# A change to a kernel

A Trainium2 kernel in raw Bass. Each change is traced through the code before it is run; then its result is given, and at the end why.

## The inputs

The reference program's inputs, by name, type and shape:

~~~text
L0_attn_hidden_states: float32 [8, 256, 256]
L0_attn_Wq: float32 [256, 256]
L0_attn_Wk: float32 [64, 256]
L0_attn_Wv: float32 [64, 256]
L0_attn_Wo: float32 [256, 256]
L0_ffn_gate_w: float32 [16, 256]
L0_ffn_expert_bias: float32 [16]
L0_ffn_w1: float32 [16, 256, 176]
L0_ffn_w2: float32 [16, 176, 256]
L0_ffn_w3: float32 [16, 256, 176]
L0_ffn_sw1: float32 [256, 352]
L0_ffn_sw2: float32 [352, 256]
L0_ffn_sw3: float32 [256, 352]
L0_c: float32 [8, 256]
L0_wmod: float32 [256, 1536]
~~~

## The kernel

This version passes the check below. Parts that the changes do not touch are left out, as marked.

~~~python
from contextlib import ExitStack
import math
import numpy as np
import concourse.bass as bass
from concourse import mybir
ALU = mybir.AluOpType
ACT = mybir.ActivationFunctionType
AX = mybir.AxisListType
F32 = mybir.dt.float32
F32R = mybir.dt.float32r
BF16 = mybir.dt.bfloat16
U32 = mybir.dt.uint32
I32 = mybir.dt.int32
P = 128
B, S, HID = 8, 256, 256
QT = S // P
NT = B * QT
KC = HID // P
# ... lines 19 to 29 left out
E, INTER, TOPK, G, TOPK_G = 16, 176, 4, 4, 2
EG = E // G
SHARED = 2
NE = E + SHARED
HA = 112
HB = INTER - HA
HW = INTER + HB
FAR = 1e30
W13, W2A, W2B = KC * 2 * INTER, HID, HID
O2A, O2B = W13, W13 + W2A
O13L, O2AL = W13 + W2A + W2B, 2 * W13 + W2A + W2B
RAW = W13 + W2A + W2B
WE = RAW + W13 + W2A
EARLY = 7
ROW = HID + 2 * E
CAP = P + NT * P
# ... lines 46 to 54 stand in the diff
    inv = (1.0 / np.float32(THETA) ** (np.arange(0, D, 2, dtype=np.float32) / np.float32(D))).astype(np.float32)
    freqs = np.arange(S, dtype=np.float32)[:, None] * inv[None, :]
    cos, sin = np.cos(freqs).astype(np.float32), np.sin(freqs).astype(np.float32)
    rope = np.stack([np.concatenate([cos, cos], 1), np.concatenate([-sin, sin], 1)], 1)
    rope = rope.reshape(QT, P, 2, D).transpose(1, 2, 0, 3)
    lower = (np.arange(G)[None, :] < np.arange(G)[:, None]).astype(np.float32)
    key, col = np.arange(P)[:, None], np.arange(SC)[None, :]
    key, query = np.where(col < K1, key + P, key), np.where(col < K1, col + P, col - K1)
    allowed = (key <= query) & (key > query - WINDOW)
    p = np.arange(P)
    wide = lambda x: np.ascontiguousarray(np.broadcast_to(np.asarray(x, np.float32).reshape(1, -1), (P, np.size(x))))
    fill = P * np.arange(E)
    fill[0] = -1
    return {
        "mask": np.where(allowed, 0.0, -1e5).astype(np.float32),
# ... lines 70 to 72 left out
        "small": np.concatenate([
# ... lines 74 to 77 left out
            (TOPK * (np.arange(NT)[None, :] * P + p[:, None])).astype(np.float32),
            (TOPK * NT * P + np.arange(TILES)[None, :] * P + p[:, None]).astype(np.float32),
# ... lines 80 to 85 left out
for _name, _n in (("lower", G * G), ("iota", E), ("base", E), ("fill", E), ("tok", NT), ("spare", TILES), ("row", 1), ("behind", 1), ("rows", 1)):
# ... lines 87 to 98 left out
for _m in range(len(GROUPS) + 1):
    for _step in (ROUTE1 + " " + ROUTE2 if _m <= LAST else TABLES).split():
# ... lines 101 to 104 left out
def build(nc, a, out):
    with ExitStack() as whole:
        def sb(name, shape, dt=F32, ctx=whole):
            return ctx.enter_context(nc.sbuf_tensor(name, shape, dt))
        def sem(name):
            return whole.enter_context(nc.semaphore(name))
        mod_rows = nc.dram_tensor("mod_rows", [B, 4, HID], F32, kind="Internal").ap()
        x1d = nc.dram_tensor("x1d", [NT, P, HID], F32, kind="Internal").ap()
        rows_d = nc.dram_tensor("rows_d", [SLOT_ROWS, ROW], F32, kind="Internal").ap()
        y_d = nc.dram_tensor("y_d", [Y_ROWS, HID], F32, kind="Internal").ap()
        hrow = sb("hrow", [P, NT, ROW])
        gate_t = hrow[:, :, HID:HID + E]
        ident = sb("ident", [P, P])
        slots = sb("slots", [P, NT, TOPK], U32)
        raw = sb("raw", [P, 2, RAW])
        shared = sb("w_shared", [P, SHARED, WE], F32R)
        t = named({
            "row": sb("tab_row", [1, TILES], I32),
            "expert": sb("tab_expert", [1, TILES], I32),
            "spare": sb("tab_spare", [P, TILES], I32),
        })
        r = named({
            "small": sb("small", [P, SMALL_N]), "bias": sb("bias", [P, E]), "before": sb("before", [P, P], BF16),
            "ones": sb("ones", [P, P], BF16), "cum": sb("cum", [P, NT + 1, E], BF16), "slots": slots,
            "worked": sem("r_worked"), "small_in": sem("r_small_in"), "before_set": sem("r_before_set"), "ones_set": sem("r_ones_set"),
            "counted": sem("r_counted"), "placed": sem("r_placed"), "sent": [sem(f"r_sent{b}") for b in range(B)],
        })
        low = sb("w_low", [P, EARLY - SHARED, WE])
        routed = nc.alloc_sbuf_tensor_at("w_routed", [P, E, WE], F32R, offset=address(nc, low))
        w = named({
            "raw": raw, "shared": shared, "routed": routed,
            "raw_in": [sem(f"w_raw_in{j}") for j in range(2)],
            "high": sem("w_high"), "low": sem("w_low"), "low_b": sem("w_low_b"),
        })
        attention(nc, a, mod_rows, x1d, rows_d, hrow, gate_t, ident, w, r)
        sb("w_rest", [P, E - EARLY + SHARED, WE])
        experts(nc, a, out, mod_rows, x1d, rows_d, y_d, hrow, gate_t, t, w, r, ident)
def address(nc, tensor):
    return nc.lookup_mloc(tensor).addr
def home(w, n):
    return w.shared[:, n] if n < SHARED else w.routed[:, n - SHARED]
def load_raw(sp, a, w, n):
    if n >= 2:
        sp.wait_ge(w.low, n - 1)
        sp.wait_ge(w.low_b, n - 1)
    sp.dma_start(w.raw[:, n % 2], a["w_raw"][n]).then_inc(w.raw_in[n % 2], 16)
def split_early(pool, w, n):
    dst, src = home(w, n), w.raw[:, n % 2]
    pool.wait_ge(w.raw_in[n % 2], 16 * (n // 2) + 16)
    pool.tensor_copy(dst[:, 0:RAW], src).then_inc(w.high, 1)
    split_low(pool, w, n)
def split_low(pool, w, n):
    dst, src = home(w, n), w.raw[:, n % 2]
    pool.wait_ge(w.high, n + 1)
    pool.tensor_tensor(dst[:, RAW:WE], src[:, 0:O2B], dst[:, 0:O2B].bitcast(F32), ALU.subtract).then_inc(w.low, 1)
def split_low_b(dve, w, n):
    dst, src = home(w, n), w.raw[:, n % 2]
    dve.wait_ge(w.high, n + 1)
    dve.tensor_tensor(dst[HB:P, O2B:RAW], src[HB:P, O2B:RAW], dst[HB:P, O2B:RAW].bitcast(F32), ALU.subtract).then_inc(w.low_b, 1)
def named(semaphores):
    return type("Semaphores", (), semaphores)
def after(eng, sem, count):
    if not (isinstance(count, int) and count <= 0):
        eng.wait_ge(sem, count)
def attention(nc, a, mod_rows, x1d, rows_d, hrow, gate_t, ident, w, r):
    with ExitStack() as ctx:
        def sb(name, shape, dt=F32):
            return ctx.enter_context(nc.sbuf_tensor(name, shape, dt))
        def sem(name):
            return ctx.enter_context(nc.semaphore(name))
# ... lines 175 to 199 left out
        ht = sb("ht", [P, KC, S])
        hth = sb("hth", [P, KC, S], F32R)
        htl = sb("htl", [P, KC, S], F32R)
# ... lines 203 to 225 left out
        x1 = sb("x1", [P, NT, HID])
        late = sb("late", [P, 4, QT, HID])
        gated, xhat2, scaled2, h2t = (late[:, j] for j in range(4))
# ... lines 229 to 240 left out
        s = named({n: sem(n) for n in (
# ... lines 242 to 246 left out
            "stats2_done mv2_done var2_eps rstd2_done xhat2_done scaled2_done h2_done h2_t h2t_done logits_mm gate_done").split()})
        x_in = [sem(f"x_in{b}") for b in range(B // 2)]
        mod_in = [sem(f"mod_in{p}") for p in range(2)]
# ... lines 250 to 254 left out
        def _(sp):
# ... lines 256 to 260 left out
            def load_mod(b, p):
                if not (isinstance(b, int) and b < 2):
                    sp.wait_ge(s.h2_done, b - 1)
                src = mod_rows[bass.ds(b, 1), 0:3].rearrange("o r h -> o (r h)").to_broadcast([P, 3 * HID])
                sp.dma_start(mod[:, p].rearrange("p r h -> p (r h)"), src).then_inc(mod_in[p], 16)
            load_x(0)
            load_raw(sp, a, w, 0)
            load_raw(sp, a, w, 1)
# ... lines 269 to 280 left out
            sp.dma_start(mod_rows.rearrange("b r h -> b (r h)"), rows.rearrange("b r h -> b (r h)")).then_inc(s.rows_stored, 16)
# ... lines 282 to 284 left out
            def store_x1(b):
                sp.wait_ge(s.x1_done, b + 1)
                sp.dma_start(x1d[b * QT:(b + 1) * QT].rearrange("t p h -> p t h"), x1[:, b * QT:(b + 1) * QT]).then_inc(s.x1_stored, 16)
            load_raw(sp, a, w, 2)
            load_raw(sp, a, w, 3)
            for b in range(2, B):
                if b + 2 < EARLY + 2:
                    load_raw(sp, a, w, b + 2)
# ... lines 293 to 295 left out
            for e in range(E):
                sp.dma_start(rows_d[e * CAP:e * CAP + P], zeros[:]).then_inc(s.heads_zeroed, 16)
# ... lines 298 to 302 left out
        def _(pool):
# ... lines 304 to 311 left out
            def rotate_sin(b):
                pool.wait_ge(s.qkv_done, b + 1)
                after(pool, s.rot_done, b)
                half = D // 2
                for t in range(QT):
                    src = qkv[:, b % 2, t, 0:(H + KV) * D].rearrange("p (g d) -> p g d", d=D)
                    dst = rsin[:, t].rearrange("p (g d) -> p g d", d=D)
                    for lo, frm in ((0, half), (half, 0)):
                        tab = rope[:, 1, t, lo:lo + half].unsqueeze(1).to_broadcast([P, H + KV, half])
                        pool.tensor_tensor(dst[:, :, lo:lo + half], src[:, :, frm:frm + half], tab, ALU.mult).then_inc(s.rsin_done, 1)
# ... lines 322 to 324 left out
            def normed_v(b, p):
                after(pool, s.pv_mm, 2 * b - 2)
                pool.wait_ge(s.rn_done, b + 1)
                for t in range(QT):
                    pool.tensor_tensor(
                        v[:, p, t, :, 0:D], qkv[:, p, t, (H + KV) * D:].rearrange("p (g d) -> p g d", d=D),
                        rn[:, t * NG + H + KV:(t + 1) * NG].unsqueeze(2).to_broadcast([P, KV, D]), ALU.mult).then_inc(s.v_done, 1)
# ... lines 332 to 362 left out
        def _(act):
# ... lines 364 to 366 left out
            act.activation(wqkvh[:], wqkv[:], ACT.Copy).then_inc(s.wqkvh_done, 1)
            act.wait_ge(s.cols_done, 2)
            def modulated(b):
# ... lines 370 to 372 left out
                for c in range(KC):
                    scale, shift = (mod_cols[:, 2 * r + c, bass.ds(b, 1)] for r in (1, 0))
                    act.activation(ht[:, c], tp[:, c], ACT.Identity, scale=scale, bias=shift).then_inc(s.ht_done, 1)
                    act.activation(hth[:, c], tp[:, c], ACT.Identity, scale=scale, bias=shift).then_inc(s.hth_done, 1)
            def copy_qkv(b):
# ... lines 378 to 381 left out
                act.activation(qkv[:, b % 2], qkv_ps[:, :, 0:QKV], ACT.Copy).then_inc(s.qkv_done, 1)
# ... lines 383 to 386 left out
            def copy_qkt(b, p):
                after(act, s.scores_mm, 2 * b - 2)
                act.wait_ge(s.k_t, b + 1)
                act.activation(kt[:, p].rearrange("p g q -> p (g q)"), qkv_ps[:, 0, :], ACT.Copy).then_inc(s.kt_done, 1)
                act.wait_ge(s.q_t, b + 1)
                act.activation(qt[:, p], tp[:], ACT.Copy).then_inc(s.qt_done, 1)
            def copy_counted(m):
# ... lines 394 to 396 left out
                act.activation(placed[:, 0:n], pv[:, QT * E:(QT + n) * E].rearrange("p (t e) -> p t e", e=E), ACT.Copy).then_inc(r.placed, 1)
# ... lines 398 to 409 left out
            def step(b, ahead, lead, here, lag):
                if ahead:
                    modulated(b + 2)
                if b == -2:
                    act.activation(mask[:], mask_f[:], ACT.Copy).then_inc(s.mask_set, 1)
                    act.activation(ident_b[:], ident[:], ACT.Copy).then_inc(s.mask_set, 1)
                    act.wait_ge(s.wo_in, 32)
                    act.activation(woh[:], wo[:], ACT.Copy).then_inc(s.woh_done, 1)
                    act.wait_ge(r.small_in, 48)
                    act.activation(r.before[:], before_f[:], ACT.Copy).then_inc(r.before_set, 1)
# ... lines 420 to 423 left out
                if lag:
                    act.wait_ge(s.attn_t, b)
                    after(act, s.wo_mm, b - 1)
                    act.activation(oth[:], tp[:], ACT.Copy).then_inc(s.oth_done, 1)
# ... lines 428 to 431 left out
                if b == -1:
                    act.wait_ge(s.rows_mm, 1)
                    act.activation(rows.rearrange("b r h -> b (r h)")[:, 0:512], sc_ps[0:B, 0, :], ACT.Copy).then_inc(s.rows_copied, 1)
                    act.activation(rows.rearrange("b r h -> b (r h)")[:, 512:1024], sc_ps[0:B, 1, :], ACT.Copy).then_inc(s.rows_copied, 1)
# ... lines 436 to 442 left out
                if lag:
                    act.wait_ge(s.h2_t, b)
                    after(act, s.logits_mm, b - 1)
                    act.activation(h2t, tp[:], ACT.Copy).then_inc(s.h2t_done, 1)
# ... lines 447 to 453 left out
        def _(dve):
# ... lines 455 to 458 left out
            dve.tensor_scalar(ct_tanh[:], ct_tanh[:], 0.5, 0.5, ALU.mult, ALU.add).then_inc(s.consts_set, 1)
            dve.wait_ge(s.consts_set, 1)
            dve.tensor_tensor(ct_silu[:], ct_tanh[:], ct[:], ALU.mult).then_inc(s.ct_silu_done, 1)
# ... lines 462 to 464 left out
            dve.tensor_scalar(mod_cols[:, 2:4], cols[:, 2:4], 1.0, None, ALU.add).then_inc(s.cols_done, 1)
            def layernorm1_stats(b):
# ... lines 467 to 481 left out
                dve.tensor_scalar(veps[:], mv[:, :, 1], LN_EPS, None, ALU.add).then_inc(s.var_eps, 1)
            def layernorm1_apply(b):
                after(dve, s.xhat_t, b)
                dve.wait_ge(s.rstd_done, b + 1)
                for t in range(QT):
                    dve.tensor_scalar(xhat[:, t], x1[:, bass.ds(b * 2 + t, 1)].rearrange("p o h -> p (o h)"), mv[:, t, 0:1], rstd[:, t:t + 1],
                                      ALU.subtract, ALU.mult).then_inc(s.xhat_done, 1)
            def rotate_cos(b):
                dve.wait_ge(s.qkv_done, b + 1)
                for t in range(QT):
                    tab = rope[:, 0, t].unsqueeze(1).to_broadcast([P, H + KV, D])
                    dve.tensor_tensor(rcos[:, t].rearrange("p (g d) -> p g d", d=D), qkv[:, b % 2, t, 0:(H + KV) * D].rearrange("p (g d) -> p g d", d=D),
                                      tab, ALU.mult).then_inc(s.rcos_done, 1)
            def centre(b):
# ... lines 496 to 498 left out
                dve.tensor_tensor(qkv[:, b % 2, :, 0:(H + KV) * D], rcos[:], rsin[:], ALU.add).then_inc(s.rot_done, 1)
                dve.wait_ge(s.rot_done, b + 1)
                dve.tensor_reduce(sums[:], groups, AX.X, ALU.add).then_inc(s.sums_done, 1)
                dve.wait_ge(s.sums_done, b + 1)
                dve.scalar_tensor_tensor(out=groups, in0=sums[:].unsqueeze(2).to_broadcast([P, QT * NG, D]), scalar=-1.0 / D, in1=groups,
                                         op0=ALU.mult, op1=ALU.add).then_inc(s.centered, 1)
            def mean_square(b):
                dve.wait_ge(s.squared, b + 1)
                dve.tensor_reduce(sumsq[:], squares[:].rearrange("p t (g d) -> p (t g) d", d=D), AX.X, ALU.add).then_inc(s.sumsq_done, 1)
                dve.wait_ge(s.sumsq_done, b + 1)
                dve.tensor_scalar(meansq[:], sumsq[:], 1.0 / D, QK_EPS, ALU.mult, ALU.add).then_inc(s.rn_eps, 1)
            def normed_q(b):
                dve.wait_ge(s.rn_done, b + 1)
                after(dve, s.q_t, b)
                dve.tensor_tensor(qn[:].rearrange("p t (g d) -> p t g d", d=D), qkv[:, b % 2, :, 0:H * D].rearrange("p t (g d) -> p t g d", d=D),
                                  rn[:].rearrange("p (t g) -> p t g", g=NG)[:, :, 0:H].unsqueeze(3).to_broadcast([P, QT, H, D]),
                                  ALU.mult).then_inc(s.q_done, 1)
            def normed_k(b):
                after(dve, s.k_t, b)
                for t in range(QT):
                    for c in range(KV):
                        dve.tensor_scalar(kn[:, t, c], qkv[:, b % 2, t, (H + c) * D:(H + c + 1) * D].unsqueeze(1).to_broadcast([P, REP, D]),
                                          rn[:, t * NG + H + c:t * NG + H + c + 1], None, ALU.mult).then_inc(s.k_done, 1)
            def normalise(b, g):
# ... lines 523 to 530 left out
                dve.tensor_tensor(attn[:, :, g * REP * D:(g + 1) * REP * D].rearrange("p t (h d) -> p t h d", d=D), o[:, :, :, 0:D],
                                  rden[:].unsqueeze(3).to_broadcast([P, QT, REP, D]), ALU.mult).then_inc(s.attn_done, 1)
            def residual(b, p):
# ... lines 534 to 539 left out
                dve.tensor_tensor(x1_b, gated, x1_b, ALU.add).then_inc(s.x1_done, 1)
            def layernorm2(b):
# ... lines 542 to 550 left out
                dve.tensor_scalar(veps2[:], mv2[:, :, 1], LN_EPS, None, ALU.add).then_inc(s.var2_eps, 1)
            def normed2(b):
                after(dve, s.scaled2_done, b)
                dve.wait_ge(s.rstd2_done, b + 1)
                for t in range(QT):
                    dve.tensor_scalar(xhat2[:, t], x1[:, bass.ds(b * 2 + t, 1)].rearrange("p o h -> p (o h)"), mv2[:, t, 0:1], rstd2[:, t:t + 1],
                                      ALU.subtract, ALU.mult).then_inc(s.xhat2_done, 1)
            def modulate(b, p):
                dve.wait_ge(s.xhat2_done, (b + 1) * QT)
                dve.tensor_tensor(scaled2, xhat2, mod[:, p, 2:3].to_broadcast([P, QT, HID]), ALU.mult).then_inc(s.scaled2_done, 1)
                dve.wait_ge(s.scaled2_done, b + 1)
                dve.tensor_tensor(hrow[:, b * QT:(b + 1) * QT, 0:HID], scaled2, mod[:, p, 1:2].to_broadcast([P, QT, HID]), ALU.add).then_inc(s.h2_done, 1)
            def split_h(b):
# ... lines 564 to 566 left out
                dve.tensor_tensor(htl[:], ht[:], hth[:].bitcast(F32), ALU.subtract).then_inc(s.htl_done, 1)
            def step(b, ahead, lead, here, lag):
# ... lines 569 to 595 left out
                if b == -1:
                    dve.wait_ge(s.rows_copied, 2)
                    dve.tensor_scalar(rows[:, 2], rows[:, 2], 1.0, None, ALU.add).then_inc(s.rows_done, 1)
                    gates = rows[:, 0:4:3]
                    dve.tensor_scalar(rows_neg, gates, -1.0, None, ALU.mult).then_inc(s.rows_neg_done, 1)
# ... lines 601 to 604 left out
                    dve.tensor_scalar(rows_sign, rows_sign, 2.0, -1.0, ALU.mult, ALU.add).then_inc(s.rows_sign_done, 1)
                    dve.wait_ge(s.rows_neg_done, 2)
                    dve.wait_ge(s.rows_sign_done, 2)
                    dve.scalar_tensor_tensor(out=gates, in0=rows_neg, scalar=0.25, in1=rows_sign, op0=ALU.max, op1=ALU.mult).then_inc(s.rows_done, 1)
# ... lines 609 to 635 left out
        def _(pe):
# ... lines 637 to 663 left out
            def project(b):
# ... lines 665 to 671 left out
                for t in range(QT):
                    mm = split3(qkv_ps[:, t, 0:QKV], [hth[:, c, t * P:(t + 1) * P] for c in range(KC)], [htl[:, c, t * P:(t + 1) * P] for c in range(KC)],
                                [wqkvh[:, c] for c in range(KC)], [wqkvl[:, c] for c in range(KC)])
                mm.then_inc(s.qkv_mm, 1)
            def turn_qk(b):
# ... lines 677 to 686 left out
                after(pe, s.oth_done, b - 1)
                after(pe, s.otl_done, b - 1)
# ... lines 689 to 711 left out
            def weigh(b, p, g):
# ... lines 713 to 717 left out
                if g == 0:
# ... lines 719 to 721 left out
                    after(pe, s.gate_done, b - 1)
# ... lines 723 to 726 left out
                pe.matmul(o[:, 0], masked[:], v[:, p, 1, g].unsqueeze(1).to_broadcast([P, REP, D + 1]), start=True, stop=False, skip_group_check=True)
# ... lines 728 to 733 left out
            def step(b, ahead, lead, here, lag):
# ... lines 735 to 743 left out
                if lag:
# ... lines 745 to 748 left out
                    else:
                        pe.wait_ge(s.qt_done, min(b + 1, B))
                        after(pe, s.h2t_done, b - 1)
# ... lines 752 to 757 left out
                if lag:
# ... lines 759 to 762 left out
                    after(pe, s.gated_done, b - 1)
# ... lines 764 to 780 left out
                if lag:
# ... lines 782 to 786 left out
                    for t in range(QT):
                        for c in range(KC):
                            mm = pe.transpose(tp[:, c, t * P:(t + 1) * P], hrow[:, (b - 1) * QT + t, c * P:(c + 1) * P], ident[:])
# ... lines 790 to 802 left out
def scratch(alloc, n):
    return named({
# ... lines 805 to 807 left out
        "idxf": alloc("idxf", [P, n, TOPK], F32), "onehot": alloc("onehot", [P, n, TOPK, E], F32), "picked": alloc("picked", [P, n, E], F32),
        "pick": alloc("pick", [P, n, E], BF16), "wsel": alloc("wsel", [P, n, E], F32), "wsum": alloc("wsum", [P, n], F32),
        "id2": alloc("id2", [P, n, E], F32), "id3": alloc("id3", [P, n, E], F32), "place": alloc("place", [P, n, E], F32),
        "place_k": alloc("place_k", [P, n, TOPK, E], F32), "slot_f": alloc("slot_f", [P, n, TOPK], F32),
# ... lines 812 to 814 left out
def choose(dve, r, g, hrow, m):
# ... lines 816 to 819 left out
    gate_t = hrow[:, here, HID:HID + E]
    n_gate = [P, n, G, G]
    dve.wait_ge(r.small_in, 48)
    dve.tensor_scalar(g.sig[:, 0:n], gate_t, 0.5, 0.5, ALU.mult, ALU.add).then_inc(r.worked, 1)
    dve.wait_ge(r.worked, at("sig"))
    dve.tensor_tensor(g.biased[:, 0:n], g.sig[:, 0:n], r.bias[:].unsqueeze(1).to_broadcast([P, n, E]), ALU.add).then_inc(r.worked, 1)
# ... lines 826 to 828 left out
    other, own = g.gmax[:, 0:n].unsqueeze(2).to_broadcast(n_gate), g.gmax[:, 0:n].unsqueeze(3).to_broadcast(n_gate)
# ... lines 830 to 833 left out
    dve.tensor_tensor(g.g_eq[:, 0:n], g.g_eq[:, 0:n], lower.unsqueeze(1).to_broadcast(n_gate), ALU.mult).then_inc(r.worked, 1)
    dve.wait_ge(r.worked, at("geqm"))
    dve.tensor_tensor(g.g_gt[:, 0:n], g.g_gt[:, 0:n], g.g_eq[:, 0:n], ALU.add).then_inc(r.worked, 1)
    dve.wait_ge(r.worked, at("ggt", 2))
    dve.tensor_reduce(g.rank[:, 0:n], g.g_gt[:, 0:n], AX.X, ALU.add).then_inc(r.worked, 1)
    dve.wait_ge(r.worked, at("rank"))
    dve.tensor_scalar(g.gfar[:, 0:n], g.rank[:, 0:n], float(TOPK_G), -FAR, ALU.is_ge, ALU.mult).then_inc(r.worked, 1)
    dve.tensor_scalar(g.rank[:, 0:n], g.rank[:, 0:n], float(TOPK_G), None, ALU.is_lt).then_inc(r.worked, 1)
    dve.wait_ge(r.worked, at("gfar", 2))
    spread = lambda x: x[:, 0:n].unsqueeze(3).to_broadcast([P, n, G, EG])
    b4 = g.biased[:, 0:n].rearrange("p t (g k) -> p t g k", g=G)
    dve.tensor_tensor(b4, b4, spread(g.rank), ALU.mult).then_inc(r.worked, 1)
    dve.wait_ge(r.worked, at("maskg"))
    dve.tensor_tensor(b4, b4, spread(g.gfar), ALU.add).then_inc(r.worked, 1)
# ... lines 848 to 854 left out
    dve.tensor_copy(g.idxf[:, 0:n], g.idx[:, 0:n, 0:TOPK]).then_inc(r.worked, 1)
    dve.wait_ge(r.worked, at("idxf"))
    n_hot = [P, n, TOPK, E]
    dve.tensor_tensor(g.onehot[:, 0:n], c("iota").unsqueeze(1).unsqueeze(1).to_broadcast(n_hot), g.idxf[:, 0:n].unsqueeze(3).to_broadcast(n_hot), ALU.is_equal).then_inc(r.worked, 1)
    dve.wait_ge(r.worked, at("onehot"))
    dve.tensor_reduce(g.picked[:, 0:n], g.onehot[:, 0:n].rearrange("p t k e -> p t e k"), AX.X, ALU.add).then_inc(r.worked, 1)
    dve.wait_ge(r.worked, at("picked"))
    dve.tensor_copy(g.pick[:, 0:n], g.picked[:, 0:n]).then_inc(r.worked, 1)
    for t in range(n):
        dve.tensor_tensor(r.cum[:, t0 + t + 1], r.cum[:, t0 + t], g.picked[:, t], ALU.add).then_inc(r.worked, 1)
        dve.wait_ge(r.worked, at("cum", t + 1))
    dve.tensor_tensor(g.wsel[:, 0:n], g.picked[:, 0:n], g.sig[:, 0:n], ALU.mult).then_inc(r.worked, 1)
    dve.wait_ge(r.worked, at("wsel"))
    dve.tensor_reduce(g.wsum[:, 0:n], g.wsel[:, 0:n], AX.X, ALU.add).then_inc(r.worked, 1)
# ... lines 869 to 871 left out
    dve.tensor_tensor(gate_t, g.wsel[:, 0:n], g.wsum[:, 0:n].unsqueeze(2).to_broadcast([P, n, E]), ALU.mult).then_inc(r.worked, 1)
    dve.scalar_tensor_tensor(out=g.id2[:, 0:n], in0=g.onehot[:, 0:n, 2], scalar=2.0, in1=g.onehot[:, 0:n, 1], op0=ALU.mult, op1=ALU.add).then_inc(r.worked, 1)
    dve.wait_ge(r.worked, at("id2"))
    dve.scalar_tensor_tensor(out=g.id3[:, 0:n], in0=g.onehot[:, 0:n, 3], scalar=3.0, in1=g.id2[:, 0:n], op0=ALU.mult, op1=ALU.add).then_inc(r.worked, 1)
    dve.wait_ge(r.worked, at("id3"))
    dve.tensor_tensor(hrow[:, here, HID + E:ROW].bitcast(I32), g.id3[:, 0:n], c("tok")[:, here].unsqueeze(2).to_broadcast([P, n, E]), ALU.add).then_inc(r.worked, 1)
# ... lines 878 to 884 left out
def place_rows(dve, r, g, counted, m):
    t0, n = GROUPS[m]
    at = lambda name: WORKED[name, 1, m]
    dve.tensor_tensor(g.place[:, 0:n], counted[:, 0:n], constant(r, "base").unsqueeze(1).to_broadcast([P, n, E]), ALU.add).then_inc(r.worked, 1)
    dve.wait_ge(r.worked, at("place"))
    dve.tensor_tensor(g.place_k[:, 0:n], g.onehot[:, 0:n], g.place[:, 0:n].unsqueeze(2).to_broadcast([P, n, TOPK, E]), ALU.mult).then_inc(r.worked, 1)
    dve.wait_ge(r.worked, at("place_k"))
    dve.tensor_reduce(g.slot_f[:, 0:n], g.place_k[:, 0:n], AX.X, ALU.add).then_inc(r.worked, 1)
    dve.wait_ge(r.worked, at("slot_f"))
    dve.tensor_copy(r.slots[:, t0:t0 + n], g.slot_f[:, 0:n]).then_inc(r.worked, 1)
def send_rows(pool, r, rows_d, hrow, t):
    m = max(m for m in range(len(GROUPS)) if GROUPS[m][0] <= t)
    pool.wait_ge(r.worked, WORKED["slots", 1, m])
    for k in range(TOPK):
        pool.indirect_dma_start(rows_d, bass.IndirectOffsetOnAxis(ap=r.slots[:, t, k:k + 1], axis=0), hrow[:, t], None).then_inc(r.sent[t // QT], 16)
def experts(nc, a, out, mod_rows, x1d, rows_d, y_d, hrow, gate_t, tab, w, r, ident):
    with ExitStack() as ctx:
        def sb(name, shape, dt=F32):
            return ctx.enter_context(nc.sbuf_tensor(name, shape, dt))
        def sem(name):
            return ctx.enter_context(nc.semaphore(name))
        XR, YR, XB, HB3 = 6, 3, 3, 2
        xin = sb("xin", [P, XR, ROW])
        xh = sb("f_xh", [P, XB, KC, P], F32R)
        xl = sb("f_xl", [P, XB, KC, P], F32R)
        silu = sb("silu", [P, 2, INTER])
        hid = sb("hid", [P, HB3, HW])
        hth = sb("f_hth", [P, 2, 2, P], F32R)
        htl = sb("f_htl", [P, 2, 2, P], F32R)
        yout = sb("yout", [P, YR, HID])
        to = sb("to", [P, TILES], I32)
        taken = [address(nc, xin)]
        def within(name, shape, dt):
            at = taken[0]
            taken[0] += (math.prod(shape[1:]) * (2 if dt == BF16 else 4) + 31) // 32 * 32
            assert taken[0] <= address(nc, xin) + 4 * XR * ROW
            return nc.alloc_sbuf_tensor_at("l_" + name, shape, dt, offset=at)
        g = scratch(within, QT)
        upto = within("upto", [P, E, E], F32)
        count = within("count", [P, E], F32)
        filled = within("filled", [P, E, E], F32)
        tiles = within("tiles", [P, E], F32)
        origin = within("origin", [P, E], F32)
        upto_end = within("upto_end", [P, E, E], F32)
        end = within("end", [P, E], F32)
        past = within("past", [P, E + 1], F32)
        mine = within("mine", [P, E], F32)
        own_row = within("own_row", [P, E], F32)
        own_e = within("own_e", [P, E], F32)
# ... lines 934 to 941 stand in the diff
        totals = route_ps[:, QT * E:(QT + 1) * E]
        spread_ps = route_ps[:, P:P + 2 * TILES].rearrange("p (j i) -> p j i", j=2)
        xt_ps = ctx.enter_context(nc.psum_tensor("xt_ps", [P, KC, P], F32))
# ... lines 945 to 965 stand in the diff
        def starts(u):
# ... lines 967 to 1026 stand in the diff
                act.wait_ge(s.xt, j + 1)
                if j >= XB:
                    act.wait_ge(s.up, last[j - XB] + 1)
                act.activation(xh[:, j % XB], xt_ps[:], ACT.Copy).then_inc(s.xh, 1)
            def gate(u):
                act.wait_ge(s.up, u + 1)
                after(act, s.hid, u - 1)
                act.activation(silu[:, u % 2], up[:, u % 2, 0:INTER], ACT.Silu).then_inc(s.silu, 1)
            def high(u):
                act.wait_ge(s.ht, u + 1)
                after(act, s.down, u - 1)
                act.activation(hth[:, u % 2].rearrange("p c q -> p (c q)"), ht_ps[:, u % 2, 0:2 * P], ACT.Copy).then_inc(s.hth, 1)
            def evacuate(j):
                kind, t = jobs[j]
                act.wait_ge(s.down, last[j] + 1)
                if kind == "shared":
                    act.wait_ge(r.sent[t // QT], 16 * TOPK * QT)
                    act.activation(hrow[:, t, 0:HID], y_ps[:, j % 2, 0:HID], ACT.Copy).then_inc(s.evac, 1)
                else:
                    if t >= YR:
                        act.wait_ge(y_sent[t % YR], 16 * (t // YR))
                    act.activation(yout[:, t % YR], y_ps[:, j % 2, 0:HID], ACT.Copy).then_inc(s.evac, 1)
            def split_high(n):
                act.wait_ge(w.raw_in[n % 2], 16 * (n // 2) + 16)
                act.activation(home(w, n)[:, 0:RAW], w.raw[:, n % 2], ACT.Copy).then_inc(w.high, 1)
            def step(u):
                for n in range(EARLY, NE):
                    if u == HIGH_AT[n]:
# ... lines 1055 to 1067 stand in the diff
                dve.wait_ge(s.xh, j + 1)
                dve.tensor_tensor(xl[:, j % XB], xt_ps[:], xh[:, j % XB].bitcast(F32), ALU.subtract).then_inc(s.xl, 1)
            def target(i):
                e = nc.values_load(tab.expert[0:1, i:i + 1], engines=[mybir.EngineType.DVE], min_val=0, max_val=E - 1,
                                   skip_runtime_bounds_check_because="held to E - 1 when worked out")
                ids = xin[:, i % XR, bass.ds(e + (HID + E), 1)].bitcast(I32)
                dve.tensor_tensor(to[:, i:i + 1], ids, tab.spare[:, i:i + 1], ALU.bitwise_or).then_inc(s.to, 1)
                return xin[:, i % XR, bass.ds(e + HID, 1)]
            def hidden(u):
                j, _ = units[u]
                kind, i = jobs[j]
                if kind == "routed":
                    dve.wait_ge(x_in[i % XR], 16 * (i // XR) + 16)
                    weight = target(i)
                dve.wait_ge(s.silu, u + 1)
                after(dve, s.ht, u - 1)
                for to_cols, cols, done in ((slice(INTER, HW), slice(HA, INTER), s.dup), (slice(0, INTER), slice(0, INTER), s.hid)):
                    y = up[:, u % 2, INTER + cols.start:INTER + cols.stop]
                    if kind == "routed":
                        dve.scalar_tensor_tensor(out=hid[:, u % HB3, to_cols], in0=silu[:, u % 2, cols], scalar=weight, in1=y,
                                                 op0=ALU.mult, op1=ALU.mult).then_inc(done, 1)
                    else:
                        dve.tensor_tensor(hid[:, u % HB3, to_cols], silu[:, u % 2, cols], y, ALU.mult).then_inc(done, 1)
            def low(u):
                dve.wait_ge(s.hth, u + 1)
# ... lines 1093 to 1114 stand in the diff
                dve.memset(past[:, 0:1], 1.0).then_inc(r.worked, 1)
                n_e = [P, E, E]
                dve.tensor_tensor(upto[:], c("iota").unsqueeze(1).to_broadcast(n_e), c("iota").unsqueeze(2).to_broadcast(n_e), ALU.is_le).then_inc(r.worked, 1)
                dve.tensor_copy(count[:], totals).then_inc(r.worked, 1)
                dve.wait_ge(r.worked, at("count"))
                dve.tensor_tensor(filled[:], count[:].unsqueeze(2).to_broadcast(n_e), c("fill").unsqueeze(1).to_broadcast(n_e), ALU.is_gt).then_inc(r.worked, 1)
                dve.wait_ge(r.worked, at("filled"))
                dve.tensor_reduce(tiles[:], filled[:], AX.X, ALU.add).then_inc(r.worked, 1)
                dve.tensor_tensor(origin[:], count[:], c("base"), ALU.add).then_inc(r.worked, 1)
                dve.wait_ge(r.worked, at("tiles"))
                dve.tensor_tensor(upto_end[:], tiles[:].unsqueeze(1).to_broadcast(n_e), upto[:], ALU.mult).then_inc(r.worked, 1)
                dve.wait_ge(r.worked, at("upto_end"))
                dve.tensor_reduce(end[:], upto_end[:], AX.X, ALU.add).then_inc(r.worked, 1)
                dve.wait_ge(r.worked, at("end"))
                dve.tensor_scalar(past[:, 1:E + 1], end[:], c("row"), None, ALU.is_le).then_inc(r.worked, 1)
                dve.scalar_tensor_tensor(out=origin[:], in0=end[:], scalar=-float(P), in1=origin[:], op0=ALU.mult, op1=ALU.add).then_inc(r.worked, 1)
# ... lines 1131 to 1133 left out
                dve.scalar_tensor_tensor(out=own_row[:], in0=origin[:], scalar=c("rows"), in1=mine[:], op0=ALU.add, op1=ALU.mult).then_inc(r.worked, 1)
                dve.tensor_tensor(own_e[:], mine[:], c("iota"), ALU.mult).then_inc(r.worked, 1)
                dve.wait_ge(r.worked, at("own_e"))
                dve.tensor_reduce(cols[:, 0:1], own_row[:], AX.X, ALU.add).then_inc(r.worked, 1)
                dve.tensor_reduce(cols[:, 1:2], own_e[:], AX.X, ALU.add).then_inc(r.worked, 1)
            def tables():
                dve.wait_ge(s.spread, 1)
                dve.tensor_copy(tab.row[:], spread_ps[0:1, 0]).then_inc(r.worked, 1)
                dve.tensor_copy(tab.expert[:], spread_ps[0:1, 1]).then_inc(r.worked, 1)
                dve.tensor_copy(first_row[:], spread_ps[:, 0]).then_inc(r.worked, 1)
                dve.wait_ge(r.worked, at("tables", 3))
                dve.scalar_tensor_tensor(out=first_row[:], in0=spread_ps[:, 1], scalar=float(CAP), in1=first_row[:], op0=ALU.mult, op1=ALU.subtract).then_inc(r.worked, 1)
                dve.wait_ge(r.worked, at("pad"))
                dve.scalar_tensor_tensor(out=tab.spare[:], in0=first_row[:], scalar=c("behind"), in1=c("spare"), op0=ALU.is_gt, op1=ALU.mult).then_inc(r.worked, 1)
            choose(dve, r, g, hrow, LAST)
            def step(u):
                if starts(u + 2):
# ... lines 1151 to 1159 stand in the diff
                    place_rows(dve, r, g, counted, LAST)
                if u == -1:
                    count_tiles()
                if 0 <= u < N:
                    hidden(u)
                if u == 0:
# ... lines 1166 to 1176 stand in the diff
            def load_expert(u):
                kind, i = jobs[units[u][0]]
                if kind == "routed":
                    held[u] = nc.values_load(tab.expert[0:1, i:i + 1], engines=[mybir.EngineType.PE], min_val=0, max_val=E - 1,
                                             skip_runtime_bounds_check_because="held to E - 1 when worked out")
            def weights(u):
                j, e = units[u]
                kind, i = jobs[j]
                if kind == "shared":
                    return lambda rows, lo, hi: w.shared[0:rows, e, lo:hi]
                return lambda rows, lo, hi: w.routed[0:rows, bass.ds(held[u], 1), lo:hi].rearrange("p o n -> p (o n)")
            def turn_x(j):
                kind, i = jobs[j]
                if kind == "shared":
                    src = hrow[:, i]
                else:
                    pe.wait_ge(x_in[i % XR], 16 * (i // XR) + 16)
                    src = xin[:, i % XR]
                after(pe, s.xl, j)
                for c in range(KC):
                    mm = pe.transpose(xt_ps[:, c], src[:, c * P:(c + 1) * P], ident[:])
                mm.then_inc(s.xt, 1)
            def up_mm(u):
                j, _ = units[u]
                at = weights(u)
                pe.wait_ge(s.xl, j + 1)
                after(pe, s.hid, u - 1)
                if jobs[j][0] == "routed":
                    n = min(jobs[j][1], E - 1) + SHARED + 1
                    if n > EARLY:
                        pe.wait_ge(w.low, n)
                        pe.wait_ge(w.low_b, n)
                o = up[:, u % 2, 0:2 * INTER]
                for c in range(KC):
                    wh, wl = at(P, c * 2 * INTER, (c + 1) * 2 * INTER), at(P, O13L + c * 2 * INTER, O13L + (c + 1) * 2 * INTER)
                    pe.matmul(o, xh[:, j % XB, c], wh, start=(c == 0), stop=False)
                    pe.matmul(o, xl[:, j % XB, c], wh, start=False, stop=False)
                    mm = pe.matmul(o, xh[:, j % XB, c], wl, start=False, stop=(c == KC - 1))
                mm.then_inc(s.up, 1)
            def turn(u):
                pe.wait_ge(s.dup, u + 1)
                pe.wait_ge(s.hid, u + 1)
                after(pe, s.htl, u - 1)
                pe.transpose(ht_ps[:, u % 2, 0:P], hid[:, u % HB3, 0:P], ident[:])
                pe.transpose(ht_ps[:, u % 2, P:2 * P], hid[:, u % HB3, HA:HW], ident[:]).then_inc(s.ht, 1)
            def down_mm(u):
                j, e = units[u]
                at = weights(u)
                q = u % 2
# ... lines 1226 to 1235 stand in the diff
                pe.matmul(o, hth[0:HA, q, 0], at(HA, O2AL, WE), start=False, stop=False)
                pe.matmul(o, hth[:, q, 1], at(P, O2B, RAW), start=False, stop=False)
                pe.matmul(o, htl[:, q, 1], at(P, O2B, RAW), start=False, stop=end).then_inc(s.down, 1)
            def step(u):
                if starts(u + 2):
                    turn_x(units[u + 2][0])
                if 0 <= u < N:
                    up_mm(u)
                if u == -2:
                    count_before(pe, r, g, counted, LAST)
                    pe.wait_ge(r.worked, WORKED["cum", QT, LAST])
                    pe.matmul(totals, r.ones[:], r.cum[:, NT], start=True, stop=True).then_inc(r.counted, 1)
                if u == 0:
                    pe.wait_ge(r.worked, WORKED["cols", 2, LAST + 1])
                    for j in range(2):
                        mm = pe.matmul(spread_ps[:, j], cols[0:TILES, j:j + 1].to_broadcast([TILES, P]), ident[0:TILES, 0:TILES], start=True, stop=True)
                    mm.then_inc(s.spread, 1)
# ... lines 1253 to 1259 left out
def lay_out(i):
# ... lines 1261 to 1267 left out
    w13 = np.concatenate([w1, w3], 2).reshape(NE, KC, P, 2 * INTER).transpose(0, 2, 1, 3).reshape(NE, P, W13)
    w2a = np.concatenate([w2[:, 0:HA], np.zeros((NE, P - HA, HID), np.float32)], 1)
# ... lines 1270 to 1282 left out
def kernel(**inputs):
# ... lines 1284 to 1291 left out
    out = nc.dram_tensor("out", (NT, P, HID), F32, kind="ExternalOutput").ap()
# ... lines 1293 to 1295 left out
~~~

## The check

Each version is built for the chip and then run in the instruction-level simulator with its race detector on. The run must end, and the outputs must be finite and agree with the reference within bounds. A version can fail by a data race, a semaphore race, a deadlock, NaN or inf, wrong values, a read of memory that it has not written, or a refusal by the build. The simulator fills memory that was never written with NaN and refuses most reads of bytes that still belong to an earlier tile.

## Change 1, to the kernel above

~~~diff
--- before.py
+++ after.py
@@ -46,9 +46,10 @@
 TILES = TOPK * NT + E
 SLOT_ROWS = E * CAP
 Y_ROWS = TOPK * NT * P + TILES * P
-FIRST = 8
-HIGH_AT = {7: -2, 8: 0, 9: 3, 10: 15, 11: 17, 12: 19, 13: 21, 14: 23, 15: 25, 16: 27, 17: 29}
-LOW_DVE = (11, 13, 15, 17)
+FIRST = NT
+HIGH_AT = {7: -2, 8: 0, 9: 4, 10: 9, 11: 12, 12: 16, 13: 19, 14: 21, 15: 24, 16: 26, 17: 28}
+BY_POOL = (1, 4, 6, 9, 11, 14)
+BY_DVE = tuple(t for t in range(NT) if t not in BY_POOL)
 K1, K0, SC = 128, 192, 320
 PC = 384
 def constants():
@@ -934,8 +935,8 @@
         cols = within("cols", [P, 2], F32)
         first_row = within("first_row", [P, TILES], F32)
         yt = nc.alloc_sbuf_tensor_at("yt", [P, NT, TOPK * HID], F32, offset=address(nc, w.routed))
-        x1t = nc.alloc_sbuf_tensor_at("x1t", [P, NT, HID], F32, offset=address(nc, w.routed) + 4 * NT * TOPK * HID)
         gb = w.raw[:].rearrange("p a n -> p (a n)")[:, 0:B * HID].rearrange("p (b h) -> p b h", b=B)
+        x1t = w.raw[:].rearrange("p a n -> p (a n)")[:, B * HID:(B + 1) * HID]
         up = ctx.enter_context(nc.psum_tensor("up", [P, 2, 512], F32))
         route_ps = ctx.enter_context(nc.psum_tensor("route_ps", [P, 512], F32))
         counted = route_ps[:, 0:QT * E].rearrange("p (t e) -> p t e", e=E)
@@ -945,21 +946,20 @@
         ht_ps = ctx.enter_context(nc.psum_tensor("ht_ps", [P, 2, 512], F32))
         y_ps = ctx.enter_context(nc.psum_tensor("y_ps", [P, 2, 512], F32))
         s = named({n: sem("f_" + n) for n in (
-            "xt xh xl up silu hid dup ht hth htl down evac to summed stored added1 added2 gated spread").split()})
+            "xt xh xl up silu hid dup ht hth htl down evac to spread scaled based "
+            "p_pairs p_summed p_gated p_stored odd pairs gated stored").split()})
         x_in = [sem(f"f_x_in{j}") for j in range(XR)]
         y_sent = [sem(f"f_y_sent{j}") for j in range(YR)]
         yt_in = [sem(f"f_yt_in{t}") for t in range(NT)]
-        x1_in = [sem(f"f_x1_in{j}") for j in range(4)]
+        x1_in = sem("f_x1_in")
         gb_in, out_sent = sem("f_gb_in"), sem("f_out_sent")
-        jobs = [("shared", t) for t in range(FIRST)] + [("routed", i) for i in range(TILES)] + [("shared", t) for t in range(FIRST, NT)]
+        jobs = [("shared", t) for t in range(FIRST)] + [("routed", i) for i in range(TILES)]
         units = [(j, e) for j, (kind, _) in enumerate(jobs) for e in range(SHARED if kind == "shared" else 1)]
         first = [units.index((j, 0)) for j in range(len(jobs))]
         last = [first[j] + (SHARED if jobs[j][0] == "shared" else 1) - 1 for j in range(len(jobs))]
         N = len(units)
-        both = [(t, t + FIRST) for t in range(FIRST)]
-        finals = [t for pair in both for t in pair]
-        routed_before = lambda j: max(0, min(j - FIRST, TILES))
         block = ctx.enter_context(nc.Block())
+        base_at = {8 + 4 * t: t for t in range(NT)}
         def stream(step, lag):
             for u in range(-2, N + lag):
                 step(u)
@@ -967,60 +967,68 @@
             return 0 <= u < N and units[u][1] == 0
         def ends(u):
             return 0 <= u < N and last[units[u][0]] == u
-        def store(sp, c):
-            sp.wait_ge(s.stored, c + 1)
-            sp.dma_start(out[finals[c]], x1t[:, finals[c]]).then_inc(out_sent, 16)
         @block.sync
         def _(sp):
-            for n in range(EARLY + 2, EARLY + 3):
+            for n in range(EARLY + 2, NE):
                 load_raw(sp, a, w, n)
             for b in range(B):
                 sp.wait_ge(r.sent[b], 16 * TOPK * QT)
             sp.wait_ge(r.worked, WORKED["masks", 1, LAST + 1])
             for i in range(TILES):
-                if i == 0:
-                    load_raw(sp, a, w, EARLY + 3)
-                if i >= XR - 2 and i % 2 == 0 and EARLY + 4 + (i - XR + 2) // 2 < NE:
-                    load_raw(sp, a, w, EARLY + 4 + (i - XR + 2) // 2)
                 if i >= XR:
                     sp.wait_ge(s.hid, first[FIRST + i - XR] + 1)
                 row = nc.values_load(tab.row[0:1, i:i + 1], engines=[mybir.EngineType.SP], min_val=0, max_val=SLOT_ROWS - P,
                                      skip_runtime_bounds_check_because="sums of tiles stay inside the rows")
                 sp.dma_start(xin[:, i % XR], rows_d[bass.ds(row, P)]).then_inc(x_in[i % XR], 16)
-            sp.wait_ge(w.low_b, NE)
-            for b in range(B):
-                sp.dma_start(gb[:, b], mod_rows[b:b + 1, 3].to_broadcast([P, HID])).then_inc(gb_in, 16)
+                if i == XR:
+                    sp.wait_ge(w.low, NE)
+                    sp.wait_ge(w.low_b, NE)
+                    for b in range(B):
+                        sp.dma_start(gb[:, b], mod_rows[b:b + 1, 3].to_broadcast([P, HID])).then_inc(gb_in, 16)
+                if i in base_at:
+                    t = base_at[i]
+                    after(sp, s.based, t)
+                    sp.dma_start(x1t, x1d[t]).then_inc(x1_in, 16)
             for j in range(YR):
                 sp.wait_ge(y_sent[j], 16 * len(range(j, TILES, YR)))
-            for c, t in enumerate(finals):
+            for t in range(NT):
                 rows = y_d[t * P * TOPK:(t + 1) * P * TOPK].rearrange("(p k) h -> p (k h)", k=TOPK)
                 sp.dma_start(yt[:, t], rows).then_inc(yt_in[t], 16)
-                if t % 4 == 0:
-                    sp.dma_start(x1t[:, t:t + 4], x1d[t:t + 4].rearrange("t p h -> p t h")).then_inc(x1_in[t // 4], 16)
-            for c in range(NT):
-                store(sp, c)
+            for t in range(NT):
+                if t in BY_POOL:
+                    sp.wait_ge(s.p_stored, BY_POOL.index(t) + 1)
+                else:
+                    sp.wait_ge(s.stored, BY_DVE.index(t) + 1)
+                sp.dma_start(out[t], yt[:, t, 0:HID]).then_inc(out_sent, 16)
             sp.wait_ge(out_sent, 16 * NT)
         @block.gpsimd
         def _(pool):
-            split_low(pool, w, EARLY)
-            for t in range(12, NT):
-                send_rows(pool, r, rows_d, hrow, t)
-            for n in range(EARLY + 1, LOW_DVE[0]):
+            for n in range(EARLY, NE):
                 split_low(pool, w, n)
+                if 12 + n - EARLY < NT:
+                    send_rows(pool, r, rows_d, hrow, 12 + n - EARLY)
+            pool.wait_ge(gb_in, 16 * B)
             for i in range(TILES):
-                n = LOW_DVE[0] + i // 2
-                if i % 2 == 0 and n < NE and n not in LOW_DVE:
-                    pool.wait_ge(w.low, n)
-                    split_low(pool, w, n)
                 pool.wait_ge(s.evac, FIRST + i + 1)
                 pool.wait_ge(s.to, i + 1)
                 pool.indirect_dma_start(y_d, bass.IndirectOffsetOnAxis(ap=to[:, i:i + 1], axis=0), yout[:, i % YR], None)\
                     .then_inc(y_sent[i % YR], 16)
-            for c, t in enumerate(finals):
+                if i - 2 in base_at:
+                    t = base_at[i - 2]
+                    shared_t = hrow[:, t, 0:HID]
+                    pool.tensor_tensor(shared_t, shared_t, gb[:, t // QT], ALU.mult).then_inc(s.scaled, 1)
+                    pool.wait_ge(s.scaled, t + 1)
+                    pool.wait_ge(x1_in, 16 * (t + 1))
+                    pool.tensor_tensor(shared_t, shared_t, x1t, ALU.add).then_inc(s.based, 1)
+            for c, t in enumerate(BY_POOL):
                 pool.wait_ge(yt_in[t], 16)
-                pool.tensor_tensor(yt[:, t, 0:2 * HID], yt[:, t, 0:2 * HID], yt[:, t, 2 * HID:4 * HID], ALU.add).then_inc(s.added1, 1)
-                pool.wait_ge(s.added1, c + 1)
-                pool.tensor_tensor(yt[:, t, 0:HID], yt[:, t, 0:HID], yt[:, t, HID:2 * HID], ALU.add).then_inc(s.added2, 1)
+                pool.tensor_tensor(yt[:, t, 0:2 * HID], yt[:, t, 0:2 * HID], yt[:, t, 2 * HID:4 * HID], ALU.add).then_inc(s.p_pairs, 1)
+                pool.wait_ge(s.p_pairs, c + 1)
+                pool.tensor_tensor(yt[:, t, 0:HID], yt[:, t, 0:HID], yt[:, t, HID:2 * HID], ALU.add).then_inc(s.p_summed, 1)
+                pool.wait_ge(s.p_summed, c + 1)
+                pool.tensor_tensor(yt[:, t, 0:HID], yt[:, t, 0:HID], gb[:, t // QT], ALU.mult).then_inc(s.p_gated, 1)
+                pool.wait_ge(s.p_gated, c + 1)
+                pool.tensor_tensor(yt[:, t, 0:HID], yt[:, t, 0:HID], hrow[:, t, 0:HID], ALU.add).then_inc(s.p_stored, 1)
         @block.scalar
         def _(act):
             def high_x(j):
@@ -1055,13 +1063,18 @@
                         split_high(n)
                 if starts(u + 2):
                     high_x(units[u + 2][0])
-                if ends(u - 4) and units[u - 4][0] < FIRST + TILES:
+                if ends(u - 4):
                     evacuate(units[u - 4][0])
                 if 0 <= u < N:
                     gate(u)
                 if 0 <= u - 2 < N:
                     high(u - 2)
             stream(step, 4)
+            for c, t in enumerate(BY_DVE):
+                act.wait_ge(yt_in[t], 16)
+                if c >= 2:
+                    act.wait_ge(s.stored, c - 1)
+                act.activation(up[:, c % 2, 0:HID], yt[:, t, 0:HID], ACT.Copy).then_inc(s.odd, 1)
         @block.vector
         def _(dve):
             def low_x(j):
@@ -1093,22 +1106,18 @@
                 dve.tensor_tensor(htl[:, u % 2].rearrange("p c q -> p (c q)"), ht_ps[:, u % 2, 0:2 * P],
                                   hth[:, u % 2].rearrange("p c q -> p (c q)").bitcast(F32), ALU.subtract).then_inc(s.htl, 1)
             def combine(c):
-                t = finals[c]
-                dve.wait_ge(s.added2, c + 1)
-                total = yt[:, t, 0:HID]
-                if t < FIRST:
-                    dve.wait_ge(s.evac, FIRST)
-                    dve.tensor_tensor(total, total, hrow[:, t, 0:HID], ALU.add).then_inc(s.summed, 1)
-                else:
-                    j = TILES + t
-                    dve.wait_ge(s.down, last[j] + 1)
-                    dve.tensor_tensor(total, y_ps[:, j % 2, 0:HID], total, ALU.add).then_inc(s.summed, 1)
-                dve.wait_ge(s.summed, c + 1)
+                t = BY_DVE[c]
+                total = up[:, c % 2, 0:HID]
+                dve.wait_ge(s.odd, c + 1)
+                for k in range(1, TOPK):
+                    after(dve, s.pairs, c * (TOPK - 1) + k - 1)
+                    dve.tensor_tensor(total, total, yt[:, t, k * HID:(k + 1) * HID], ALU.add).then_inc(s.pairs, 1)
+                dve.wait_ge(s.pairs, (c + 1) * (TOPK - 1))
                 dve.wait_ge(gb_in, 16 * B)
-                dve.tensor_tensor(yt[:, t, HID:2 * HID], total, gb[:, t // QT], ALU.mult).then_inc(s.gated, 1)
+                dve.tensor_tensor(total, total, gb[:, t // QT], ALU.mult).then_inc(s.gated, 1)
                 dve.wait_ge(s.gated, c + 1)
-                dve.wait_ge(x1_in[t // 4], 16)
-                dve.tensor_tensor(x1t[:, t], yt[:, t, HID:2 * HID], x1t[:, t], ALU.add).then_inc(s.stored, 1)
+                dve.wait_ge(s.based, NT)
+                dve.tensor_tensor(yt[:, t, 0:HID], total, hrow[:, t, 0:HID], ALU.add).then_inc(s.stored, 1)
             at = lambda name, n=1: WORKED[name, n, LAST + 1]
             c = lambda name: constant(r, name)
             def count_tiles():
@@ -1151,9 +1160,6 @@
                     low_x(units[u + 2][0])
                 for n in range(EARLY, NE):
                     if u == HIGH_AT[n] + 1:
-                        if n in LOW_DVE:
-                            after(dve, w.low, n)
-                            split_low(dve, w, n)
                         split_low_b(dve, w, n)
                 if u == -2:
                     dve.wait_ge(r.counted, LAST + 1)
@@ -1166,11 +1172,9 @@
                     tables()
                 if 0 <= u - 2 < N:
                     low(u - 2)
-                if ends(u - 4) and units[u - 4][0] >= FIRST + TILES:
-                    c = (units[u - 4][0] - FIRST - TILES) * 2
-                    combine(c)
-                    combine(c + 1)
             stream(step, 4)
+            for c in range(len(BY_DVE)):
+                combine(c)
         @block.tensor
         def _(pe):
             held = {}
@@ -1226,10 +1230,7 @@
                 pe.wait_ge(s.htl, u + 1)
                 begin, end = first[j] == u, last[j] == u
                 if begin and j >= 2:
-                    if j - 2 < FIRST + TILES:
-                        pe.wait_ge(s.evac, j - 1)
-                    else:
-                        pe.wait_ge(s.summed, (j - 2 - FIRST - TILES) * 2 + 2)
+                    pe.wait_ge(s.evac, j - 1)
                 o = y_ps[:, j % 2, 0:HID]
                 pe.matmul(o, hth[0:HA, q, 0], at(HA, O2A, O2B), start=begin, stop=False)
                 pe.matmul(o, htl[0:HA, q, 0], at(HA, O2A, O2B), start=False, stop=False)
~~~

### Trace

1. The diff, in order.
 - Constants: `FIRST` goes from 8 to `NT` = 16, `HIGH_AT` is re-timed, `LOW_DVE` goes, and `BY_POOL` and `BY_DVE` arrive.
 - Overlays: `x1t` moves from behind `yt` into `raw`, columns 2048 to 2303, and shrinks to one tile.
 - Semaphores: `scaled based p_pairs p_summed p_gated p_stored odd pairs` are new, `summed added1 added2` go, and `x1_in` becomes a single semaphore.
 - Jobs: 16 shared then 80 routed. `base_at = {8 + 4*t: t}`.
 - SP: raw loads move to the front, `gb` loads come at i == 6, base loads at i = 8, 12, ..., 68, and the output comes from `yt`.
 - Pool: `split_low` for all remaining experts, a `gb_in` wait, scaling and basing of `hrow` in the tile loop, and a tail for six tiles.
 - Act: evacuates every job; its tail copies `yt` into `up`.
 - DVE: `combine` moves to a tail and accumulates in `up`. PE: `down_mm` always waits on `s.evac`.

2. Units. Shared jobs give 32 units and routed jobs 80, so N = 112. Routed tile i is unit 32 + i and job 16 + i. `Y_ROWS` and `TILES` = 4*16+16 = 80 are unchanged.

3. Weights. Can the earlier `load_raw` calls hang? `load_raw(17)` waits for `w.low` and `w.low_b` at 16, which is n = 15 finished: high at u = 24, low_b at u = 25. Act needs raw 17 at u = 28. Act, DVE and Pool need no routed row before that. `split_low(n)` needs only `w.high` at n+1. Routed expert 15 waits for `w.low` at 18, and n = 17 is split at u = 28 and 29. This closes.

4. Sends. `send_rows` for 12 to 15 follow n = 7 to 10, and the last needs `HIGH_AT[10]` = 9. `evacuate` of shared tile 12 comes at u = 25+4 = 29 and waits for `r.sent[6]`, fed by n = 7 and 8. Tile 14 comes at u = 33, fed by n = 9 and 10. This closes.

5. Overlay in `raw`. One partition has 2*1216 = 2432 floats; `gb` takes 0 to 2047 and `x1t` 2048 to 2303, inside it. SP writes them only after `sp.wait_ge(w.low, NE)` and `sp.wait_ge(w.low_b, NE)`, when all raw readers are done (each `split_low` itself waited for `w.high`). First base load is at i = 8, after the wait at i = 6. This closes.

6. `gb_in` on Pool. Pool waits for 128 before sending tile 0. SP issues `gb` after loading tile 6, which waits `s.hid` at `first[16]+1` = 33. Unit 32's hid needs no Pool send; `yout` has three slots, so Act first waits on `y_sent` at tile 3. No cycle here.

7. Pool's basing operands are fp32 SBUF, legal for GpSimd. The Trainium skill's GPSIMD page says that consecutive Pool instructions are no barrier between its cores; the code waits on `s.scaled` between the two. `s.evac` at 27 when i = 10 covers all 16 shared evacuations, so `hrow[:, t]` is final. The data are sound if these lines are reached.

8. The SP-Pool handshake: can SP's wait on `s.based` block the row loads that Pool's progress needs? In SP's loop, after the row load of tile i: `after(sp, s.based, t)`.
 - i = 8, t = 0: count 0, no wait; `x1t` is loaded.
 - i = 12, t = 1: SP waits for `s.based` ≥ 1, with tiles 0 to 12 loaded.
 The first `based` increment is on Pool at `i - 2 in base_at`, which is i = 10, after `pool.wait_ge(s.evac, FIRST + i + 1)`, i.e. 27. That is the evacuation of job 26, tile 10.

9. When does Act evacuate tile 10? `ends(u - 4)` gives u = 42+4 = 46. In the same `step`, before it, stands `if starts(u + 2): high_x(units[u + 2][0])`. At u = 46 that is unit 48, tile 16. In general evacuating tile k follows `high_x` for tile k+6, on Act's own in-order stream.

10. `high_x(j)` holds `act.wait_ge(s.xt, j + 1)`. `s.xt` is raised by PE's `turn_x(j)`, which for a routed tile runs `pe.wait_ge(x_in[i % XR], 16 * (i // XR) + 16)`. For tile 13 this is `x_in[1]` ≥ 48, needing the loads of tiles 1, 7 and 13. SP stands at i = 12, so only 32 has come. PE stops at step u = 43, and Act stops at u = 43 in `high_x` of tile 13, before evacuating tile 7.

11. The state then: `s.evac` = 16 + 7 = 23 (tiles 0 to 6). Pool in i = 7 waits for 24, so it never reaches i = 10, and `s.based` stays 0. SP waits for `s.based` ≥ 1, Pool for `s.evac`, Act for `s.xt`, PE for `x_in[1]`, which SP alone raises. Could another line raise any of these? `s.based` has one increment, on Pool; `x_in` has one, on SP after the blocking line; `s.evac` is raised only in `evacuate`. The cycle is closed. Timing does not matter, as every link is a program-order wait.

12. Does the gap rescue itself? SP is allowed tile 12 while Pool needs Act's lookahead to tile 16, so a shortage of four tiles is fixed by the constants 8, 4, 2 and 6. No.

13. Remaining places, briefly. The Act and DVE tails alternate the two banks of `up`; slot reuse waits on `s.stored` at c - 1, and each add waits on `s.pairs`. The bank for c is written after DVE has finished c - 2. `yt` overlays `routed` after all `y_sent` waits. Operands have one PSUM input. Nothing fails there, and all of it lies after the stall.

14. Weighing: no refusal or earlier race was found in the printed lines, and semaphores grow by only about two. The handshake stall is certain on every schedule and arrives about 13 tiles into the routed work, before any output is stored. The forecast is that the run stops with SP, Pool, Act and PE waiting on each other.

Verdict before the run: it deadlocks (chance of passing: 4 in 100).

### Result

The version deadlocked.

~~~text
DeadlockException: Deadlock detected!
simulate(): machine quiescent with 6 timeline(s) still parked — deadlock:
  Core 0: ACT waits for PE, PE waits for SP, SP waits for PL, PL waits for ACT.
  Core 0: ACT is stuck at I-4858 (EventSemaphore, just before kernel.py:1038): f_xt (Sem201) is 29 and must be >= 30. PE I-9569 (Matmult, kernel.py:1201) would add 1, but comes 2 instructions after I-9567, where PE is stuck; 66 more instructions would add to it.
  Core 0: PE is stuck at I-9567 (EventSemaphore, just before kernel.py:1201): f_x_in1 (Sem226) is 32 and must be >= 48. SP I-3171 (DMACopy, kernel.py:982) would add 16, but comes 3 instructions after I-3162, where SP is stuck; 11 more instructions would add to it.
  Core 0: SP is stuck at I-3162 (DMACopy, kernel.py:991): f_based (Sem216) is 0 and must be >= 1. PL I-3981 (TensorTensor, kernel.py:1022) would add 1, but comes 14 instructions after I-3959, where PL is stuck; 15 more instructions would add to it.
  Core 0: PL is stuck at I-3959 (EventSemaphore, just before kernel.py:1014): f_evac (Sem212) is 23 and must be >= 24. ACT I-4862 (Activation, kernel.py:1056) would add 1, but comes 3 instructions after I-4858, where ACT is stuck; 72 more instructions would add to it.
  Core 0: DVE is stuck at I-6339 (TensorTensor, kernel.py:1082): f_xh (Sem202) is 29 and must be >= 30. ACT I-4859 (Activation, kernel.py:1038) would add 1, but comes 1 instruction after I-4858, where ACT is stuck; 66 more instructions would add to it.
~~~

## Trying a fix

Steps 8 to 11 found it. SP stops on `f_based` 0 of 1 at i = 12, t = 1; Pool on `f_evac` 23 of 24; ACT on `f_xt` 29 of 30; PE on `f_x_in1` 32 of 48. DVE's `f_xh` follows ACT. SP needs a later slot for the base loads.

~~~diff
--- before.py
+++ after.py
@@ -986,6 +986,6 @@
                     for b in range(B):
                         sp.dma_start(gb[:, b], mod_rows[b:b + 1, 3].to_broadcast([P, HID])).then_inc(gb_in, 16)
-                if i in base_at:
-                    t = base_at[i]
+                if i - 6 in base_at:
+                    t = base_at[i - 6]
                     after(sp, s.based, t)
                     sp.dma_start(x1t, x1d[t]).then_inc(x1_in, 16)
~~~

SP now waits for `based` t after loading tile 14+4t; Pool's matching increment at tile 6+4t needs loads only through 12+4t. Conversely, Pool reaches tile 10+4t's `x1_in` wait only after SP loaded tile 16+4t, past the base load. Both directions have two tiles to spare, and the last base load is at i = 74 of 80. The risk is a race or wrong sum in the tails, which the stall hid; their waits look complete. Chance of passing: 86 in 100.

The patched version passed the check.

The run confirms, in the simulator, that the stall is gone and that the tails it hid pass; the patched version was not run on a chip. The patch cures the fault and adds no wait. The base loads now follow the row loads of tiles 14 to 74 instead of 8 to 68. The printed code shows no other place to mend.

## Why change 1 failed

A wait in a loader's loop may rest only on work that needs nothing which the loader issues after it. The rule comes from program order: SP's row loads stand behind its own wait. Before the change `x1t` had a place for every tile and was loaded after the row loop, so the loop held no wait for a place in `x1t`. Its wait on `s.hid`, which frees a slot of `xin`, stands in both versions.

A chip would hang too: every link is a wait in one engine's program order, and the Trainium skill's page on debugging hangs lists unsatisfiable semaphore waits as a cause.

The trace in hindsight. The forecast was right. Steps 8 to 11 decided it, and they hold: the message names the same four engines, each held at the wait that these steps gave. Step 12's shortage of four also recounts: the refill for t needed tile 4t + 12 loaded, and SP had loaded 4t + 8. The patched version settles, for the simulator, the places closed in steps 3 to 7 and the tails of step 13; of these the failing run never reached the basing lines of step 7 or the tails. On a chip they are not run.

To carry over. When a loader waits in its tile loop for a consumer to free a buffer, compute the highest tile that consumer needs loaded, including the lookahead of every engine between them, and compare it with the tiles the loader has issued by that wait.
